# A change to a kernel

A Trainium2 kernel in Tile. Each change is traced through the code before it is run; then its result is given, and at the end why.

## The inputs

From the reference program:

~~~python
kernel_name = 'mk_adj_resnorm_d4_adj_512_c2cbe0'
~~~

The reference program's inputs, by name, type and shape:

~~~text
x: float32 [128, 128, 512]
adj: float32 [128, 128]
L0_gnn_weight: float32 [512, 512]
L0_gnn_bias: float32 [512]
L1_gnn_W: float32 [512, 512]
L1_gnn_a: float32 [1024, 1]
L1_gnn_beta: float32 [1]
L2_gnn_b: float32 [128]
L3_gnn_w_qkv: float32 [512, 1536]
L3_gnn_w_proj: float32 [512, 512]
L3_gnn_b_proj: float32 [512]
L3_gnn_ln_gamma: float32 [512]
L3_gnn_ln_beta: float32 [512]
~~~

## The kernel

This version passes the check below. Parts that the changes do not touch are left out, as marked.

~~~python
from contextlib import ExitStack
import concourse.bass as bass
import concourse.tile as tile
from concourse import mybir
from concourse._compat import with_exitstack
from concourse.masks import make_identity
F32 = mybir.dt.float32
AF = mybir.ActivationFunctionType
ALU = mybir.AluOpType
AX = mybir.AxisListType
PSUM = bass.MemoryType.PSUM
ENG = mybir.EngineType
P = 128
D = 512
K = D // P
G = 4
FIRST = 2
PAIRS = 6
SOON = (0, 4, 0, 4, 10, 0)
WHOLE = 2
KEPT = 8
ATTENDS = 2
RUN = 6
SECTION = 2
PACE = 0
EAGER = 8
H = 8
HD = D // H
S = 32
Q = P // S
ALPHA = 0.2
EPS = 1e-5
MASKED = -1e30
BUFS = {
    "ps": 8,
    "x": 12, "xr": 2, "yT": 4, "z": 1, "e": 1, "et": 1, "eT": 3, "t": 5, "xT": 1, "v": 4,
    "qkT": 2, "pt": 1,
}
LAST, AHEAD = 14, 4
DIRECT = 12
LATER = -0.1
LANDED = 4.0
MARGIN = 1.0
LAND, ROW_LAND = 2.0, 0.0053
B11, B21, B12, B22, T3, T2, T4 = range(7)
T1 = B12
BLOCKS = 7
A11, A12, A22, S1, S2, S3, S4 = range(7)
class Event:
    def __init__(self, count=1):
        self.left, self.at, self.chains = count, 0.0, []
class Plan:
    def __init__(self):
        self.free, self.requests = {}, []
        self.slots = {name: [0.0] * n for name, n in BUFS.items()}
        self.now = 0.0
    def use(self, engine, work, take=None, late=0.05, urgent=False, follow=False):
        names = take if callable(take) else lambda: (take,) if take else ()
        return engine, work, names, late, 0 if follow else 1 if urgent else 2
    def start(self, chain, rank):
        self.step({"chain": chain, "rank": rank, "ready": self.now}, None)
    def done(self, event, late=0.0):
        event.left -= 1
        event.at = max(event.at, self.now + late)
        if not event.left:
            for r in event.chains:
                r["ready"] = max(r["ready"], event.at)
                self.step(r, None)
    def give(self, slot):
        name, i = slot
        self.slots[name][i] = self.now
    def step(self, r, value):
        for want in iter(lambda: r["chain"].send(value), None):
# ... lines 74 to 83 left out
            r["ready"], value = max(r["ready"], want.at), None
    def at(self, r):
        engine, _, take, _, order = r["want"]
        early = min(MARGIN, r["ready"] / 20) if engine == "PE" and order else 0.0
        t = max(r["ready"] + early, self.free.get(engine, 0.0))
        for name, i in self.pick(take()):
            t = max(t, self.slots[name][i])
        return t
    def pick(self, names):
        picked = []
        for name in names:
            free = self.slots[name]
            picked.append(
                min(((name, i) for i in range(len(free)) if (name, i) not in picked),
                    key=lambda slot: free[slot[1]])
            )
        return picked
# ... lines 101 to 132 left out
):
    nc = tc.nc
    NB = x.shape[0]
    dram = ctx.enter_context(tc.tile_pool(name="dram", bufs=4, space=bass.MemoryType.DRAM))
    const = ctx.enter_context(tc.tile_pool(name="const", bufs=1))
    work = ctx.enter_context(tc.tile_pool(name="work", bufs=1))
    small = ctx.enter_context(tc.tile_pool(name="small", bufs=12))
    ps = ctx.enter_context(tc.tile_pool(name="ps", bufs=1, space=PSUM))
    plan = Plan()
    use, give, done = plan.use, plan.give, plan.done
    def buf(slot, *shape):
        return work.tile([P, *shape], F32, name="{}_{}".format(*slot))
    def bank(slot, *shape):
        p = ps.tile([P, D], F32, name="{}_{}".format(*slot))
        if len(shape) == 1:
            return p[:, : shape[0]]
        return p.rearrange("p (a b) -> p a b", a=shape[0])
    def rows(src, n):
        return bass.AP(tensor=src.tensor, offset=src.offset, ap=[[0, P], [1, n]])
    def mean_rstd(src):
        yield use("DVE", 1.02)
        st = small.tile([P, 6], F32, name="st")
        nc.vector.bn_stats(st, src)
        mv, ve = mean_var(st)
        return mv, (yield from root(ve))
    def mean_var(st):
        mv = small.tile([P, 2], F32, name="mv")
        nc.vector.bn_aggr(mv, st)
        ve = small.tile([P, 1], F32, name="ve")
        nc.vector.tensor_scalar(ve, mv[:, 1:2], EPS, None, op0=ALU.add)
        return mv, ve
    def root(ve, follow=False):
        yield use("POOL", 0.65, late=0.1, urgent=True, follow=follow)
        rstd = small.tile([P, 1], F32, name="rstd")
        nc.gpsimd.tensor_tensor(rstd, ve, neghalf, op=ALU.pow)
        return rstd
    def beside(chain, rank):
        event, result = Event(), []
        def run():
            result.append((yield from chain))
            done(event)
        plan.start(run(), rank)
        return event, result
    def layernorm_act(xb):
        mv, rstd = yield from mean_rstd(xb)
        yield use("DVE", 0.21)
        nmr = small.tile([P, 1], F32, name="nmr")
        nc.vector.tensor_scalar(nmr, mv[:, 0:1], rstd, -1.0, op0=ALU.mult, op1=ALU.mult)
        yield use("ACT", 0.81)
        nc.scalar.activation(xb, xb, AF.Identity, bias=nmr, scale=rstd)
    def layernorm_dve(xb):
        mv, rstd = yield from mean_rstd(xb)
        yield use("DVE", 0.67)
        nc.vector.tensor_scalar(xb, xb, mv[:, 0:1], rstd, op0=ALU.subtract, op1=ALU.mult)
    def layernorm_sums(xb, total):
        yield use("DVE", 0.2, follow=True)
        nm = small.tile([P, 1], F32, name="nm")
        nc.vector.tensor_scalar(nm, total, -1.0 / D, None, op0=ALU.mult)
        b_sq = yield use("ACT", 1.2, "t")
        squares = small.tile([P, 1], F32, name="squares")
# ... lines 193 to 196 left out
        ve = small.tile([P, 1], F32, name="ve")
# ... lines 198 to 200 left out
        nmr = small.tile([P, 1], F32, name="nmr")
        nc.scalar.activation(nmr, nm, AF.Identity, scale=rstd)
        nc.scalar.activation(xb, xb, AF.Identity, bias=nmr, scale=rstd)
    def pool_add(dst, other, event, after=None, work=1.4):
        if after:
            yield after
        yield use("POOL", work)
        nc.gpsimd.tensor_tensor(dst, dst, other, op=ALU.add)
        done(event)
    def product(slot, lhs, rhs):
        p = bank(slot, D)
        for k in range(K):
            nc.tensor.matmul(p, lhs(k), rhs(k), start=(k == 0), stop=(k == K - 1))
        return p
    def mixed(xb, nodes, first=False):
        b0, b1 = yield use("PE", 0.9, lambda: ("ps", "yT"), late=0.2)
        p = bank(b0, K, P)
        for k in range(K):
            nc.tensor.matmul(p[:, k, :], xb[:, k * P : (k + 1) * P], nodes, start=True, stop=True)
        yT = buf(b1, K, P)
# ... lines 221 to 234 left out
        nc.tensor.matmul(p, nodes, xb, start=True, stop=True)
# ... lines 236 to 241 left out
        yT = buf(b1, K, P)
        from_squares(yT, scratch)
        return yT, b1
    def to_squares(xt, bt):
        scratch = dram.tile([P, Q, P], F32, name="x_d", bufs=16)
        yield use("SP", 0.5, late=2.3)
        to_rows(xt, scratch)
        give(bt)
        return scratch
    def from_squares(dst, scratch):
        for a in range(Q):
            nc.sync.dma_start(
                dst[:, :, a * S : (a + 1) * S],
                scratch[a * S : (a + 1) * S].rearrange("r q (k s) -> (r q) k s", k=K),
            )
    def permuted(dst, src):
        for q in range(Q):
            nc.sync.dma_start(
                dst[q::Q], src[q * P : (q + 1) * P].rearrange("(k r) o -> r k o", r=S)
            )
    def to_rows(turned, scratch):
        nc.sync.dma_start(scratch, turned)
    def from_rows(dst, scratch):
        nc.sync.dma_start(dst, scratch.rearrange("(a r) c f -> (r c) a f", a=Q))
    ident = const.tile([P, P], F32, name="ident")
    make_identity(nc, ident)
    neghalf = const.tile([P, 1], F32, name="neghalf")
    nc.gpsimd.memset(neghalf, -0.5)
    eps = const.tile([P, 1], F32, name="eps")
    nc.gpsimd.memset(eps, EPS)
    adj_sb = const.tile([P, P], F32, name="adj_sb")
    adjT = const.tile([P, P], F32, name="adjT")
    adj_cols = const.tile([P, Q, S], F32, name="adj_cols")
    ident_cols = const.tile([P, Q, S], F32, name="ident_cols")
    maskb = const.tile([P, P], F32, name="maskb")
    beta_id = const.tile([P, P], F32, name="beta_id")
    wa_rows = const.tile([P, 2, D], F32, name="wa_rows")
    beta1_sb = const.tile([P, 1], F32, name="beta1_sb")
    b2_sb = const.tile([P, 1], F32, name="b2_sb")
    w0_sb = const.tile([P, K, D], F32, name="w0_sb")
    w1_sb = const.tile([P, K, D], F32, name="w1_sb")
    wqkv_sb = const.tile([P, K, 3 * D], F32, name="wqkv_sb")
    wsum_sb = const.tile([P, 3, 3, 2, D // 2], F32, name="wsum_sb")
    wproj_sb = const.tile([P, K, D], F32, name="wproj_sb")
    bias0_sb = const.tile([P, D], F32, name="bias0_sb")
    bproj_sb = const.tile([P, D], F32, name="bproj_sb")
    gamma_sb = const.tile([P, D], F32, name="gamma_sb")
    beta3_sb = const.tile([P, D], F32, name="beta3_sb")
    xs, x_slot = {}, {}
    w0_nat, w0_slot, w0_left = [], [], [DIRECT]
    loaded = [Event() for _ in range(NB)]
    adj_in, adj_ready, bias0_in, w1_in = (Event() for _ in range(4))
    w0_chunk = [Event() for _ in range(K)]
    scalars_in, w0_in, w3_in, wa_ready, w3_ready = (Event() for _ in range(5))
    queue = [LAND]
    def landing(event, rows_of_2k):
        queue[0] = max(queue[0], plan.now + LAND) + rows_of_2k * ROW_LAND
        done(event, queue[0] - plan.now)
    def load(i, engine="SP", queue=nc.sync):
        x_slot[i] = yield use(engine, 0.5, "x")
        xs[i] = buf(x_slot[i], D)
        queue.dma_start(xs[i], x[i])
        landing(loaded[i], P)
    def matrix(dst, src):
        nc.sync.dma_start(dst, src.rearrange("(k p) o -> p k o", p=P))
    def loads():
        yield use("SP", 0.4)
        nc.sync.dma_start(adj_sb, adj)
        landing(adj_in, P // 4)
        yield from load(0, "ACT", nc.scalar)
        w0_slot.append((yield use("SP", 0.0, "qkT")))
        w0_nat.append(
            buf(w0_slot[0], G, 2 * K, P).rearrange("p b c n -> p (b c n)")[:, : K * D].rearrange(
                "p (k o) -> p k o", k=K
            )
        )
        for k in range(K):
            yield use("SP", 0.4)
            nc.sync.dma_start(w0_nat[0][:, k, :], w0[k * P : (k + 1) * P])
            landing(w0_chunk[k], P)
        yield from load(1)
        yield use("SP", 0.4)
        nc.sync.dma_start(bias0_sb, rows(bias0, D))
        landing(bias0_in, P)
        for i in range(2, 4):
            yield from load(i)
        slot = yield use("SP", 1.0, "pt")
        matrix(w1_sb, w1)
        a_sb = buf(slot, H, P).rearrange("p (s k) f -> p s (k f)", s=2)
        nc.sync.dma_start(a_sb, rows(a, 2 * D).rearrange("p (s f) -> p s f", s=2))
        landing(w1_in, (K + 2) * P)
        plan.start(logit_rows(a_sb, slot), 0)
        for i in range(4, 8):
            yield from load(i)
        yield use("SP", 2.0)
        permuted(w0_sb, w0)
        landing(w0_in, K * P)
        yield use("SP", 1.0)
        nc.sync.dma_start(beta1_sb, rows(beta1, 1))
        nc.sync.dma_start(
            b2_sb, bass.AP(tensor=b2.tensor, offset=b2.offset, ap=[[1, P], [1, 1]])
        )
        landing(scalars_in, 2 * P)
        for i in range(8, 12):
            yield from load(i)
        yield use("SP", 2.5)
        permuted(wqkv_sb, w_qkv)
        matrix(wproj_sb, w_proj)
        for dst, src in ((bproj_sb, b_proj), (gamma_sb, gamma), (beta3_sb, beta3)):
            nc.sync.dma_start(dst, rows(src, D))
        landing(w3_in, (4 * K + 3) * P)
        plan.start(weight_sums(), 0)
        for i in range(12, NB):
            yield from load(i)
    idle = []
    def fill(n):
        for i in range(n):
            nc.tensor.transpose(idle[0][:, i % K, :], ident, ident)
    def adjacency():
        b0 = yield use("PE", 2.0, "ps")
        idle.append(bank(b0, K, P))
        fill(10)
        yield adj_in
        b1 = yield use("PE", 0.3, "ps", late=0.2, urgent=True)
        p = bank(b1, K, P)
        nc.tensor.transpose(p[:, 0, :], adj_sb, ident)
# ... lines 368 to 370 left out
        give(b1)
        done(adj_ready)
        give(b0)
        yield scalars_in
# ... lines 375 to 383 left out
        )
    def weight(section, name):
        half, q = D // 2, section * D
        if name in (S1, S2, S4):
            return wsum_sb[:, section, (S1, S2, S4).index(name)]
        k, o = {A11: (0, 0), A12: (2, 0), S3: (0, half), A22: (2, half)}[name]
        return wqkv_sb[:, k : k + 2, q + o : q + o + half]
    def weight_sums():
        yield w3_in
        yield use("POOL", 6.0)
        nc.gpsimd.tensor_scalar(
            wqkv_sb[:, :, :D], wqkv_sb[:, :, :D], HD**-0.5, None, op0=ALU.mult
        )
        for s in range(3):
            for out, a, b, op in (
                (S1, S3, A22, ALU.add), (S2, S1, A11, ALU.subtract),
                (S3, A11, S3, ALU.subtract), (S4, A12, S2, ALU.subtract),
            ):
                yield use("POOL", 1.4)
                nc.gpsimd.tensor_tensor(weight(s, out), weight(s, a), weight(s, b), op=op)
        done(w3_ready)
    def logit_rows(a_sb, slot):
        yield w1_in
        wa = const.tile([P, K, 2], F32, name="wa")
        for s in range(2):
            for k in range(K):
# ... lines 410 to 414 left out
                give(b_s)
        give(slot)
        for s in range(2):
            b0 = yield use("PE", 0.5, "ps", late=0.2, urgent=True)
            p = bank(b0, K, P)
            for k in range(K):
                nc.tensor.transpose(p[:, k, :], wa[:, k, s : s + 1].to_broadcast([P, P]), ident)
            yield use("DVE", 0.7, urgent=True)
            nc.vector.tensor_copy(wa_rows[:, s, :], p.rearrange("p k f -> p (k f)"))
            give(b0)
        done(wa_ready)
    class Group:
        def __init__(self, first, size):
            self.first, self.size, self.half = first, size, size // 2
            self.s = small.tile([P, G, 2], F32, name="s")
            self.logits = [Event(2) for _ in range(size // 2)]
            self.attention = [Event() for _ in range(size // 2)]
            self.summed, self.qk = Event(), Event(8)
            self.squared = [Event() for _ in range(size)]
            self.valued = [Event(2) for _ in range(2)]
            self.rows, self.attended, self.scored = ([Event() for _ in range(size)] for _ in range(3))
            self.heads, self.o, self.sc, self.scratch = {}, {}, {}, {}
            self.eT, self.xT, self.qkT, self.v, self.slot, self.left = {}, None, None, {}, {}, {}
        def read(self, name, of):
            self.left[name] = self.left.get(name, of) - 1
            if not self.left[name]:
                give(self.slot[name])
    def early(i):
        return i - AHEAD if i >= NB - LAST else i
    sizes = [2] * FIRST + [G] * ((NB - 2 * (FIRST + PAIRS)) // G) + [2] * PAIRS
    firsts = [sum(sizes[:g]) for g in range(len(sizes))]
    group_of = [g for g, size in enumerate(sizes) for _ in range(size)]
    groups = {}
    def soon(g):
        return SOON[g - len(sizes)] if g >= len(sizes) - len(SOON) else 0
    def group(i):
        g = group_of[i]
        if g not in groups:
            first, size = firsts[g], sizes[g]
            gr = groups[g] = Group(first, size)
            rank = first - soon(g)
            for h in range(size // 2):
                plan.start(attention1(gr, h), early(first + 2 * h))
            plan.start(gather(gr), first)
            for s in range(3):
                plan.start(section(gr, s), rank + SECTION + (LATER if s == 2 else s / K))
            plan.start(tiled(gr, None, range(size)), rank)
            for b in range(0, size, ATTENDS):
                bs = tuple(range(b, min(b + ATTENDS, size)))
                for bs in (bs,) if g < len(sizes) - 1 else tuple((b,) for b in bs):
                    plan.start(attend(gr, bs), first)
        return groups[g]
    def attention1(gr, h):
        yield gr.logits[h]
# ... lines 469 to 471 left out
        st = small.tile([P, 2, Q, S // Q], F32, name="s2", bufs=4)
        nc.vector.transpose(
            st.rearrange("p i c u -> p i u c"),
            s[:, 2 * h : 2 * h + 2, 1:2, None].to_broadcast([P, 2, S // Q, Q]),
        )
        row = dram.tile([2 * Q, Q, S // Q], F32, name="s_d")
        yield use("SP", 0.5, late=2.0)
        nc.sync.dma_start(
            row.rearrange("j a u -> a j u"), st[::S].rearrange("p i c u -> p (i c) u")
        )
        bz = yield use("SP", 0.5, "z", late=2.2)
        z = buf(bz, 2, P)
        nc.sync.dma_start(
            z, row.rearrange("j a u -> (j a u)")[None, :].to_broadcast([P, 2 * P]).rearrange(
                "p (i f) -> p i f", i=2
            ),
        )
        be = yield use("DVE", 2.1, "e", urgent=True)
        nc.vector.tensor_tensor(
            z, z, s[:, 2 * h : 2 * h + 2, 0:1].to_broadcast([P, 2, P]), op=ALU.add
        )
        e = buf(be, 2, P)
        nc.vector.scalar_tensor_tensor(e, z, ALPHA, z, op0=ALU.mult, op1=ALU.max)
        give(bz)
        nc.vector.tensor_tensor(
            e, e, adj_cols.rearrange("p c r -> p (c r)")[:, None, :].to_broadcast([P, 2, P]),
            op=ALU.mult,
        )
        nmx = small.tile([P, 2], F32, name="nmx")
        nc.vector.tensor_reduce(nmx, e, axis=AX.X, op=ALU.max, negate=True)
        yield use("ACT", 1.2)
        sums = small.tile([P, 2], F32, name="sums")
        for i in range(2):
# ... lines 505 to 507 left out
            )
        bt = yield use("DVE", 1.5, "et")
        rs = small.tile([P, 2], F32, name="rs")
        nc.vector.reciprocal(rs, sums)
        et = buf(bt, Q, 2, S)
        for i in range(2):
            nc.vector.scalar_tensor_tensor(
                e[:, i, :], e[:, i, :], rs[:, i : i + 1], beta_id, op0=ALU.mult, op1=ALU.add
            )
            nc.vector.transpose(et[:, :, i, :], e[:, i, :].rearrange("p (c r) -> p c r", c=Q))
        give(be)
        scratch = dram.tile([P, Q, 2 * S], F32, name="e_d")
        yield use("SP", 0.5, late=2.0)
        to_rows(et.rearrange("p c i s -> p c (i s)"), scratch)
        give(bt)
        gr.slot[h] = yield use("SP", 0.5, "eT", late=3.8)
        eT = buf(gr.slot[h], Q, 2 * S)
        from_rows(eT, scratch)
        gr.eT[h] = eT.rearrange("p a (i s) -> p i a s", i=2)
        done(gr.attention[h])
    def gather(gr):
        n = gr.half * P
        for b in range(gr.size):
            yield gr.squared[b]
        landed = Event(gr.size)
        for b in range(gr.size):
            got = yield use("SP", 2.0, lambda: () if gr.xT else ("xT",))
            if gr.xT is None:
                gr.slot["xT"] = got
                gr.xT = buf(got, BLOCKS, 2, G // 2 * P)
            j, at = b // gr.half, b % gr.half * P
            from_squares(
                gr.xT[:, 2 * j : 2 * j + 2, :, at : at + P].rearrange("p b k n -> p (b k) n"),
                gr.scratch.pop(b),
            )
            done(landed, LANDED)
        yield landed
        yield w3_ready
        for out, a, b in ((T3, B22, B12), (T1, B12, B11), (T2, B22, T1), (T4, B21, T2)):
            yield use("POOL", 0.1 + 0.65 * gr.half)
            nc.gpsimd.tensor_tensor(
                gr.xT[:, out, :, :n], gr.xT[:, a, :, :n], gr.xT[:, b, :, :n], op=ALU.subtract
            )
        done(gr.summed)
    def section(gr, s):
        yield gr.summed
        half, n = gr.half, gr.half * P
        time = (0.9, 0.9, 0.86)[s] if half == 1 else 1.71
        wide = 2 * n
        def multiply(p, w, block, first=False, final=False):
            w, t = weight(s, w), gr.xT[:, block]
            for j in range(half if s == 2 else 2):
                for k in range(2):
                    if s == 2:
                        to = p[:, j * D // 2 : (j + 1) * D // 2]
                        lhs, rhs = t[:, k, j * P : (j + 1) * P], w[:, k, :]
                    else:
                        to = p[:, j * n : (j + 1) * n]
                        lhs, rhs = w[:, k, j * P : (j + 1) * P], t[:, k, :n]
                    nc.tensor.matmul(
                        to, lhs, rhs, start=first and j == 0 and k == 0,
                        stop=final and k == 1, skip_group_check=True,
                    )
            gr.read("xT", 7 * 3)
        def into(t, i, j):
            if s == 2:
                shape = lambda x: x.rearrange("p (b f) -> p b f", b=half)
                return shape(t), gr.v[j][:, :half, i * D // 2 : (i + 1) * D // 2]
            dst = gr.qkT[:, j * half : (j + 1) * half, s * K + 2 * i : s * K + 2 * i + 2, :]
            return t.rearrange("p (c b n) -> p c b n", c=2, b=half), dst.rearrange(
                "p b c n -> p c b n"
            )
        def finished(j):
            done(gr.valued[j] if s == 2 else gr.qk)
        def pieces(*tiles):
            if s != 1:
                return [tiles]
            return [
                tuple(
                    t[:, c].rearrange("p b (c r) -> p b c r", c=Q) if t is tiles[-1]
                    else t[:, c].rearrange("p b (r c) -> p b c r", c=Q)
                    for t in tiles
                )
                for c in range(2)
            ]
        def kept(p, event, held):
            slot = yield use("ACT", 0.6 if half == 2 else 0.38, "t", urgent=True)
            held += [slot, buf(slot, D)[:, :wide]]
            nc.scalar.copy(held[1], p)
            done(event)
        def keep(p):
            event, held = Event(), []
            plan.start(kept(p, event, held), gr.first)
            return event, held
        def added(p, kept, i, j, event):
            yield kept[0]
            yield use("DVE", (0.69 if half == 2 else 0.42) + (0.15 if s == 1 else 0), urgent=True)
            src, dst = into(p, i, j)
            other, _ = into(kept[1][1], i, j)
            for a, b, c in pieces(src, other, dst):
                nc.vector.tensor_tensor(c, a, b, op=ALU.add)
            give(kept[1][0])
            finished(j)
            done(event)
        def add(p, kept, i, j):
            event = Event()
            plan.start(added(p, kept, i, j, event), gr.first)
            return event
        def release(event, bank):
            yield event
            give(bank)
        extra = {2: ("v", "v")}.get(s, ())
        if s < 2 and gr.qkT is None:
            extra = ("qkT",)
        names = ("ps",) + extra
        got = yield use("PE", time, lambda: names[:1] if s < 2 and gr.qkT else names, late=0.2)
        if not isinstance(got[0], str):
            if s == 2:
                for j in range(2):
                    gr.slot["v", j] = got[1 + j]
                    gr.v[j] = buf(got[1 + j], 2, D)
            else:
                gr.slot["qkT"] = got[1]
                gr.qkT = buf(got[1], G, 2 * K, P)
            got = got[0]
        bx = got
        x = bank(bx, D)[:, :wide]
        multiply(x, A11, B11, True)
        m1 = keep(x)
        bz = yield use("PE", time, "ps", late=0.2)
        z = bank(bz, D)[:, :wide]
        multiply(z, A12, B21, True, True)
        plan.start(release(add(z, m1, 0, 0), bz), gr.first)
        yield m1[0]
        yield use("PE", time, late=0.2)
        multiply(x, S2, T2)
        u2 = keep(x)
        by = yield use("PE", time, "ps", late=0.2)
        y = bank(by, D)[:, :wide]
        multiply(y, S3, T3, True)
        yield u2[0]
        yield use("PE", time, late=0.2)
        multiply(x, S1, T1)
        u4 = keep(x)
        c22 = add(y, u4, 1, 1)
        yield u4[0]
        yield use("PE", time, late=0.2)
        multiply(x, S4, B22, final=True)
        def last(bx):
            yield use("ACT", (0.6 if half == 2 else 0.38) + (0.2 if s == 1 else 0), urgent=True)
            for a, c in pieces(*into(x, 0, 1)):
                nc.scalar.copy(c, a)
            give(bx)
            finished(1)
        plan.start(last(bx), gr.first)
        yield c22
        yield use("PE", time, late=0.2)
        multiply(y, A22, T4, final=True)
        plan.start(release(add(y, u2, 1, 0), by), gr.first)
    def tiled(gr, before, bs):
        yield gr.qk
        waiting = list(range(before.size)) if before else []
        for b in waiting:
            yield before.rows[b]
        now, later = bs[:3], bs[3:]
        slots = yield use(
            "PE", 0.25 + 0.87 * len(now) + (0.15 if waiting else 0),
            lambda: ("ps", "ps") * len(now), late=0.0, urgent=True,
        )
        for b in now:
            score(gr, b, slots[:2])
            slots = slots[2:]
        for n, b in enumerate(now):
            done(gr.scored[b], 0.15 - 0.87 * (len(now) - 1 - n))
        for b in later:
            slots = yield use("PE", 0.87, lambda: ("ps", "ps"), late=0.0, follow=True)
            score(gr, b, slots)
            done(gr.scored[b], 0.15)
        for b in waiting:
            slot = yield use("PE", 0.87, "ps", late=0.0, follow=True)
            attends(before, (b,), [slot])
    def score(gr, b, slots):
        p = [bank(slot, K, P) for slot in slots]
        for c in range(K):
            for j in range(2):
                rws = slice(j * HD, (j + 1) * HD)
                nc.tensor.matmul(
                    p[j][:, c, :], gr.qkT[rws, b, c, :], gr.qkT[rws, b, K + c, :],
                    start=True, stop=True,
                )
        gr.sc[b] = p, slots
    def attend(gr, bs):
        for b in bs:
            yield gr.rows[b]
        slots = yield use(
            "PE", 0.25 + 0.87 * len(bs), lambda: ("ps",) * len(bs), late=0.0, urgent=True
        )
        attends(gr, bs, slots if len(bs) > 1 else [slots])
    def attends(gr, bs, slots):
        for b, slot in zip(bs, slots):
            v, prT = gr.heads.pop(b)
            p = bank(slot, K, P)
            for c in range(K):
                for j in range(2):
                    nc.tensor.matmul(
                        p[j * HD : (j + 1) * HD, c, :],
                        v[:, (2 * c + j) * HD : (2 * c + j + 1) * HD],
                        prT[:, j * K + c], start=True, stop=True,
                    )
            gr.read("qkT", gr.size)
            gr.o[b] = p, slot, v
        for n, b in enumerate(bs):
            done(gr.attended[b], 0.2 - 0.87 * (len(bs) - 1 - n))
    def features(xt, bt, gr, b):
        gr.scratch[b] = yield from to_squares(xt, bt)
        done(gr.squared[b])
    def spill(i, xb, biased, kept, spilled):
        yield biased
        yield use("SP", 0.5, late=2.5)
        nc.sync.dma_start(kept, xb)
        give(x_slot[i])
        done(spilled)
    def fetch(i, kept, spilled, fetched):
        yield spilled
        x_slot[i] = yield use("SP", 0.5, "xr", late=3.0)
        xs[i] = buf(x_slot[i], D)
        nc.sync.dma_start(xs[i], kept)
        done(fetched)
    def batch(i):
        yield loaded[i]
        gr, xb = group(i), xs[i]
        if group_of[i] >= RUN:
            yield groups[group_of[i] - RUN].summed
        paced = Event(0)
        paced.at = (i - EAGER) * PACE
        yield paced
        b = i - gr.first
        h = b // 2
        yield adj_ready
        direct = i < DIRECT
        yT, by = yield from mixed(xb, adjT, i == 0) if direct else mixed_rows(xb, adjT)
        biased = Event()
        plan.start(pool_add(xb, bias0_sb, biased, bias0_in), i)
        yield w0_chunk[1] if direct else w0_in
        bp = yield use("PE", 3.44, "ps", late=0.2)
        w = w0_nat[0] if direct else w0_sb
        p = product(bp, lambda k: yT[:, k, :], lambda k: w[:, k, :])
        w0_left[0] -= direct
        if direct and not w0_left[0]:
            give(w0_slot[0])
        give(by)
        yield biased
        yield use("DVE", 0.69, urgent=True)
        total = small.tile([P, 1], F32, name="total")
# ... lines 762 to 776 left out
        yT, by = yield from mixed(xb, gr.eT[h][:, b % 2])
# ... lines 778 to 785 left out
        nc.vector.scalar_tensor_tensor(xb, p, 0.0, xb, op0=ALU.max, op1=ALU.add)
        give(bp)
        yield use("DVE", 0.8)
        total = small.tile([P, 1], F32, name="total")
# ... lines 790 to 793 left out
        yield from layernorm_sums(xb, total)
        bp = yield use("PE", 0.87, "ps", late=0.2, urgent=True)
        p = bank(bp, D)
        nc.tensor.matmul(p, adjT, xb, start=True, stop=True)
        yield use("DVE", 0.69, urgent=True)
        mx = small.tile([P, 1], F32, name="mx")
        nc.vector.tensor_reduce(mx, p, axis=AX.X, op=ALU.max)
# ... lines 801 to 804 left out
        nc.scalar.activation(xb, xb, AF.Identity, bias=mx)
        yield from layernorm_dve(xb)
        yield i
        bt = yield use("DVE", 0.71, "t")
        xt = buf(bt, Q, P)
        nc.vector.transpose(xt.rearrange("p q f -> p (q f)"), xb)
        plan.start(features(xt, bt, gr, b), i)
        biased = Event()
        plan.start(pool_add(xb, beta3_sb, biased), i)
        fetched = biased
        spilled = Event()
        if i < NB - KEPT:
            kept = dram.tile([P, D], F32, name="x_s", bufs=24)
            plan.start(spill(i, xb, biased, kept, spilled), i)
        yield gr.scored[b]
        sc, slots = gr.sc.pop(b)
        pr = gr.qkT[:, b]
        for j in range(2):
            yield use("DVE", 0.69, urgent=True)
            nc.vector.tensor_tensor(
                pr[:, j * K : (j + 1) * K], sc[j], maskb[:, None, :].to_broadcast([P, K, P]),
                op=ALU.add,
            )
            give(slots[j])
        yield use("DVE", 1.22)
        nmx = small.tile([P, H], F32, name="nmx3")
        nc.vector.tensor_reduce(nmx, pr, axis=AX.X, op=ALU.max, negate=True)
        sums = small.tile([P, H], F32, name="sums3")
        if i >= NB - WHOLE:
            yield use("DVE", 1.25)
            nc.vector.tensor_tensor(
                pr, pr, nmx[:, :, None].to_broadcast([P, H, P]), op=ALU.add
            )
            yield use("ACT", 1.1)
            nc.scalar.activation(pr, pr, AF.Exp)
            yield use("DVE", 1.22)
            nc.vector.tensor_reduce(sums, pr, axis=AX.X, op=ALU.add)
        else:
            for j in range(H):
                yield use("ACT", 0.58)
                nc.scalar.activation(
                    pr[:, j, :], pr[:, j, :], AF.Exp, bias=nmx[:, j : j + 1],
                    accum_out=sums[:, j : j + 1],
                )
        yield use("DVE", 1.5)
        rs = small.tile([P, H], F32, name="rs3")
        nc.vector.reciprocal(rs, sums)
        nc.vector.tensor_tensor(pr, pr, rs[:, :, None].to_broadcast([P, H, P]), op=ALU.mult)
        bt = yield use("DVE", 1.24, "pt")
        pt = buf(bt, Q, H, S)
        nc.vector.transpose(
            pt.rearrange("p c h s -> p h c s"), pr.rearrange("p h (c r) -> p h c r", c=Q)
        )
        scratch = dram.tile([P, Q, H * S], F32, name="p_d", bufs=8)
        yield use("SP", 0.5, late=2.8)
        to_rows(pt.rearrange("p c h s -> p c (h s)"), scratch)
        give(bt)
        yield use("SP", 0.5, late=4.0)
        prT = pr.rearrange("p h n -> p (h n)")
        from_rows(prT.rearrange("p (a f) -> p a f", a=Q), scratch)
        prT = prT.rearrange("p (a h s) -> p h a s", a=Q, h=H)
        j = b // gr.half
        yield gr.valued[j]
        gr.heads[b] = gr.v[j][:, b % gr.half], prT
        done(gr.rows[b])
        yield gr.attended[b]
        if i < NB - KEPT:
            fetched = Event()
            plan.start(fetch(i, kept, spilled, fetched), i)
        p, ba, v = gr.o.pop(b)
        yield use("ACT", 0.6, urgent=True)
        oT = v.rearrange("p (k n) -> p k n", k=K)
        nc.scalar.copy(oT, p)
        give(ba)
        yield from (last if i == NB - 1 else usual)(
            i, oT, v, lambda: gr.read(("v", j), gr.half), fetched
        )
    def add_rows(o, fetched, i):
        yield fetched
        added = Event()
        plan.start(pool_add(xs[i], o, added), i)
        return added
    def usual(i, oT, o, release, fetched):
        bp = yield use("PE", 3.44, "ps", late=0.2)
        p = product(bp, lambda k: oT[:, k, :], lambda k: wproj_sb[:, k, :])
        yield use("DVE", 0.69, urgent=True)
        nc.vector.tensor_tensor(o, p, bproj_sb, op=ALU.add)
        give(bp)
        added = yield from add_rows(o, fetched, i)
        xb = xs[i]
        mv, rstd = yield from mean_rstd(o)
        yield added
        b_t1 = yield use("DVE", 1.9, "t")
        t1 = buf(b_t1, D)
        nc.vector.scalar_tensor_tensor(
            t1, o, mv[:, 0:1], gamma_sb, op0=ALU.subtract, op1=ALU.mult
        )
        total = small.tile([P, 1], F32, name="total")
# ... lines 903 to 911 left out
    def last(i, oT, v, release, biased):
        xb = xs[i]
        halves = [slice(h * D // 2, (h + 1) * D // 2) for h in range(2)]
        st = small.tile([P, 2, 6], F32, name="st2", bufs=1)
        multiplied, added = [Event() for _ in halves], Event(2)
        banks = []
        def multiply():
            for h, columns in enumerate(halves):
                bp = yield use("PE", 1.72, "ps", late=0.0, follow=h > 0)
                p = bank(bp, D // 2)
                for k in range(K):
                    nc.tensor.matmul(
                        p, oT[:, k, :], wproj_sb[:, k, columns], start=(k == 0), stop=(k == K - 1)
                    )
                banks.append((p, bp))
                done(multiplied[h], 0.2)
            release()
        plan.start(multiply(), i)
        bo, o = None, None
        for h, columns in enumerate(halves):
            yield multiplied[h]
            p, bp = banks[h]
            got = yield use("DVE", 0.85, lambda: () if o else ("yT",), late=0.0, follow=True)
            if o is None:
                bo, o = got, buf(got, D)
            nc.vector.tensor_tensor(o[:, columns], p, bproj_sb[:, columns], op=ALU.add)
            nc.vector.bn_stats(st[:, h], o[:, columns])
            give(bp)
            plan.start(pool_add(xb[:, columns], o[:, columns], added, biased, 0.7), i)
        yield use("DVE", 0.35, late=0.0, follow=True)
        mv, ve = mean_var(st)
        rooted, rstd = beside(root(ve, follow=True), i)
        b_t1 = yield use("DVE", 0.76, "t", late=0.0, follow=True)
        t1 = buf(b_t1, D)
        nc.vector.scalar_tensor_tensor(
            t1, o, mv[:, 0:1], gamma_sb, op0=ALU.subtract, op1=ALU.mult
        )
        yield rooted
        yield added
        yield use("DVE", 1.8, late=0.0, follow=True)
        nc.vector.scalar_tensor_tensor(xb, t1, rstd[0], xb, op0=ALU.mult, op1=ALU.add)
        give(b_t1)
        give(bo)
        st = small.tile([P, 6], F32, name="st")
        nc.vector.bn_stats(st, xb)
        mv, ve = mean_var(st)
        rstd = yield from root(ve, follow=True)
        for h in range(2):
            yield use("DVE", 0.3, late=0.0, follow=True)
            nc.vector.tensor_scalar(
                xb[:, halves[h]], xb[:, halves[h]], mv[:, 0:1], rstd,
                op0=ALU.subtract, op1=ALU.mult,
            )
            plan.start(store_half(i, xb, halves[h]), i)
    def store_half(i, xb, columns):
        yield use("SP", 0.5)
        nc.sync.dma_start(out[i, :, columns], xb[:, columns])
# ... lines 969 to 976 left out
_INS = [
# ... lines 978 to 980 left out
def kernel(**inputs):
# ... lines 982 to 986 left out
    for name in _INS:
        arr = np.ascontiguousarray(inputs[name])
        arrays[f"in_{name}"] = arr
        args.append(
            nc.dram_tensor(f"in_{name}", arr.shape, mybir.dt.from_np(arr.dtype), kind="ExternalInput").ap()
        )
    res = nc.dram_tensor("out_0", inputs["x"].shape, F32, kind="ExternalOutput").ap()
# ... lines 994 to 998 left out
~~~

## The check

Each version is built for the chip and then run in the instruction-level simulator with its race detector on. The run must end, and the outputs must be finite and agree with the reference within bounds. A version can fail by a data race, a semaphore race, a deadlock, NaN or inf, wrong values, a read of memory that it has not written, or a refusal by the build. The simulator fills memory that was never written with NaN and refuses most reads of bytes that still belong to an earlier tile. Tile gives a tile its slot at its first write; tiles of one tag take their slots in the order in which the code first writes them, while other ready work may be reordered; a deadlock over slots is found when the kernel is built.

## Change 1, to the kernel above

~~~diff
--- before.py
+++ after.py
@@ -21,7 +21,7 @@
 KEPT = 8
 ATTENDS = 2
 RUN = 6
-SECTION = 2
+SECTION = 12
 PACE = 0
 EAGER = 8
 H = 8
@@ -33,18 +33,18 @@
 MASKED = -1e30
 BUFS = {
     "ps": 8,
-    "x": 12, "xr": 2, "yT": 4, "z": 1, "e": 1, "et": 1, "eT": 3, "t": 5, "xT": 1, "v": 4,
-    "qkT": 2, "pt": 1,
+    "x": 10, "xr": 2, "yT": 4, "z": 1, "e": 1, "et": 1, "eT": 3, "t": 5, "xT": 2, "v": 4,
+    "qk": 4, "pt": 1,
 }
 LAST, AHEAD = 14, 4
 DIRECT = 12
-LATER = -0.1
+LATER = 4
 LANDED = 4.0
 MARGIN = 1.0
 LAND, ROW_LAND = 2.0, 0.0053
-B11, B21, B12, B22, T3, T2, T4 = range(7)
-T1 = B12
-BLOCKS = 7
+B11, B21, B12, B22, T3 = range(5)
+T2, T4, T1 = B11, B21, B12
+BLOCKS = 5
 A11, A12, A22, S1, S2, S3, S4 = range(7)
 class Event:
     def __init__(self, count=1):
@@ -136,7 +136,7 @@
     dram = ctx.enter_context(tc.tile_pool(name="dram", bufs=4, space=bass.MemoryType.DRAM))
     const = ctx.enter_context(tc.tile_pool(name="const", bufs=1))
     work = ctx.enter_context(tc.tile_pool(name="work", bufs=1))
-    small = ctx.enter_context(tc.tile_pool(name="small", bufs=12))
+    small = ctx.enter_context(tc.tile_pool(name="small", bufs=8))
     ps = ctx.enter_context(tc.tile_pool(name="ps", bufs=1, space=PSUM))
     plan = Plan()
     use, give, done = plan.use, plan.give, plan.done
@@ -309,9 +309,9 @@
         nc.sync.dma_start(adj_sb, adj)
         landing(adj_in, P // 4)
         yield from load(0, "ACT", nc.scalar)
-        w0_slot.append((yield use("SP", 0.0, "qkT")))
+        w0_slot.append((yield use("SP", 0.0, "qk")))
         w0_nat.append(
-            buf(w0_slot[0], G, 2 * K, P).rearrange("p b c n -> p (b c n)")[:, : K * D].rearrange(
+            buf(w0_slot[0], 2, 2 * K, P).rearrange("p b c n -> p (b c n)").rearrange(
                 "p (k o) -> p k o", k=K
             )
         )
@@ -429,12 +429,20 @@
             self.s = small.tile([P, G, 2], F32, name="s")
             self.logits = [Event(2) for _ in range(size // 2)]
             self.attention = [Event() for _ in range(size // 2)]
-            self.summed, self.qk = Event(), Event(8)
+            self.landed, self.qk = Event(size), Event(8)
+            self.have = {t: Event() for t in (T1, T2, T3, T4)}
+            self.used = {t: Event(3) for t in (B11, B21)}
             self.squared = [Event() for _ in range(size)]
             self.valued = [Event(2) for _ in range(2)]
             self.rows, self.attended, self.scored = ([Event() for _ in range(size)] for _ in range(3))
             self.heads, self.o, self.sc, self.scratch = {}, {}, {}, {}
-            self.eT, self.xT, self.qkT, self.v, self.slot, self.left = {}, None, None, {}, {}, {}
+            self.eT, self.xT, self.slot, self.left = {}, None, {}, {}
+            self.qkT, self.v = [], []
+        def at(self, tiles, b):
+            return tiles[b // 2][:, b % 2]
+        def pair(self, tiles, j):
+            first = j * self.half
+            return tiles[first // 2][:, first % 2 : first % 2 + self.half]
         def read(self, name, of):
             self.left[name] = self.left.get(name, of) - 1
             if not self.left[name]:
@@ -457,7 +465,9 @@
                 plan.start(attention1(gr, h), early(first + 2 * h))
             plan.start(gather(gr), first)
             for s in range(3):
-                plan.start(section(gr, s), rank + SECTION + (LATER if s == 2 else s / K))
+                plan.start(
+                    section(gr, s, groups.get(g - 1)), rank + SECTION + (LATER if s == 2 else s / K)
+                )
             plan.start(tiled(gr, None, range(size)), rank)
             for b in range(0, size, ATTENDS):
                 bs = tuple(range(b, min(b + ATTENDS, size)))
@@ -479,7 +489,7 @@
         nc.sync.dma_start(
             row.rearrange("j a u -> a j u"), st[::S].rearrange("p i c u -> p (i c) u")
         )
-        bz = yield use("SP", 0.5, "z", late=2.2)
+        bz = yield use("SP", 0.5, "z", late=3.4)
         z = buf(bz, 2, P)
         nc.sync.dma_start(
             z, row.rearrange("j a u -> (j a u)")[None, :].to_broadcast([P, 2 * P]).rearrange(
@@ -517,7 +527,7 @@
             nc.vector.transpose(et[:, :, i, :], e[:, i, :].rearrange("p (c r) -> p c r", c=Q))
         give(be)
         scratch = dram.tile([P, Q, 2 * S], F32, name="e_d")
-        yield use("SP", 0.5, late=2.0)
+        yield use("SP", 0.5, late=2.6)
         to_rows(et.rearrange("p c i s -> p c (i s)"), scratch)
         give(bt)
         gr.slot[h] = yield use("SP", 0.5, "eT", late=3.8)
@@ -529,7 +539,6 @@
         n = gr.half * P
         for b in range(gr.size):
             yield gr.squared[b]
-        landed = Event(gr.size)
         for b in range(gr.size):
             got = yield use("SP", 2.0, lambda: () if gr.xT else ("xT",))
             if gr.xT is None:
@@ -540,17 +549,24 @@
                 gr.xT[:, 2 * j : 2 * j + 2, :, at : at + P].rearrange("p b k n -> p (b k) n"),
                 gr.scratch.pop(b),
             )
-            done(landed, LANDED)
-        yield landed
-        yield w3_ready
-        for out, a, b in ((T3, B22, B12), (T1, B12, B11), (T2, B22, T1), (T4, B21, T2)):
-            yield use("POOL", 0.1 + 0.65 * gr.half)
+            done(gr.landed, LANDED)
+        yield gr.landed
+        for out, a, b, when, t in (
+            (T3, B22, B12, None, T3), (T1, B12, B11, None, T1),
+            (B11, B22, T1, gr.used[B11], T2), (B21, B21, B11, gr.used[B21], T4),
+        ):
+            if when:
+                yield when
+            yield use("POOL", 0.1 + 0.65 * gr.half, urgent=True)
             nc.gpsimd.tensor_tensor(
                 gr.xT[:, out, :, :n], gr.xT[:, a, :, :n], gr.xT[:, b, :, :n], op=ALU.subtract
             )
-        done(gr.summed)
-    def section(gr, s):
-        yield gr.summed
+            done(gr.have[t], 0.1)
+    def section(gr, s, before):
+        yield gr.landed
+        yield w3_ready
+        for event in before.scored if before else ():
+            yield event
         half, n = gr.half, gr.half * P
         time = (0.9, 0.9, 0.86)[s] if half == 1 else 1.71
         wide = 2 * n
@@ -569,11 +585,13 @@
                         stop=final and k == 1, skip_group_check=True,
                     )
             gr.read("xT", 7 * 3)
+            if first and block in gr.used:
+                done(gr.used[block], 0.1)
         def into(t, i, j):
             if s == 2:
                 shape = lambda x: x.rearrange("p (b f) -> p b f", b=half)
-                return shape(t), gr.v[j][:, :half, i * D // 2 : (i + 1) * D // 2]
-            dst = gr.qkT[:, j * half : (j + 1) * half, s * K + 2 * i : s * K + 2 * i + 2, :]
+                return shape(t), gr.pair(gr.v, j)[:, :, i * D // 2 : (i + 1) * D // 2]
+            dst = gr.pair(gr.qkT, j)[:, :, s * K + 2 * i : s * K + 2 * i + 2, :]
             return t.rearrange("p (c b n) -> p c b n", c=2, b=half), dst.rearrange(
                 "p b c n -> p c b n"
             )
@@ -616,19 +634,14 @@
         def release(event, bank):
             yield event
             give(bank)
-        extra = {2: ("v", "v")}.get(s, ())
-        if s < 2 and gr.qkT is None:
-            extra = ("qkT",)
-        names = ("ps",) + extra
-        got = yield use("PE", time, lambda: names[:1] if s < 2 and gr.qkT else names, late=0.2)
-        if not isinstance(got[0], str):
-            if s == 2:
-                for j in range(2):
-                    gr.slot["v", j] = got[1 + j]
-                    gr.v[j] = buf(got[1 + j], 2, D)
-            else:
-                gr.slot["qkT"] = got[1]
-                gr.qkT = buf(got[1], G, 2 * K, P)
+        tiles, name = (gr.v, "v") if s == 2 else (gr.qkT, "qk")
+        got = yield use(
+            "PE", time, lambda: ("ps",) + (() if tiles else (name,) * (gr.size // 2)), late=0.2
+        )
+        if not tiles:
+            for m, slot in enumerate(got[1:]):
+                gr.slot[name, m] = slot
+                tiles.append(buf(slot, 2, D) if s == 2 else buf(slot, 2, 2 * K, P))
             got = got[0]
         bx = got
         x = bank(bx, D)[:, :wide]
@@ -639,13 +652,16 @@
         multiply(z, A12, B21, True, True)
         plan.start(release(add(z, m1, 0, 0), bz), gr.first)
         yield m1[0]
+        yield gr.have[T2]
         yield use("PE", time, late=0.2)
         multiply(x, S2, T2)
         u2 = keep(x)
+        yield gr.have[T3]
         by = yield use("PE", time, "ps", late=0.2)
         y = bank(by, D)[:, :wide]
         multiply(y, S3, T3, True)
         yield u2[0]
+        yield gr.have[T1]
         yield use("PE", time, late=0.2)
         multiply(x, S1, T1)
         u4 = keep(x)
@@ -661,6 +677,7 @@
             finished(1)
         plan.start(last(bx), gr.first)
         yield c22
+        yield gr.have[T4]
         yield use("PE", time, late=0.2)
         multiply(y, A22, T4, final=True)
         plan.start(release(add(y, u2, 1, 0), by), gr.first)
@@ -688,11 +705,12 @@
             attends(before, (b,), [slot])
     def score(gr, b, slots):
         p = [bank(slot, K, P) for slot in slots]
+        qk = gr.at(gr.qkT, b)
         for c in range(K):
             for j in range(2):
                 rws = slice(j * HD, (j + 1) * HD)
                 nc.tensor.matmul(
-                    p[j][:, c, :], gr.qkT[rws, b, c, :], gr.qkT[rws, b, K + c, :],
+                    p[j][:, c, :], qk[rws, c, :], qk[rws, K + c, :],
                     start=True, stop=True,
                 )
         gr.sc[b] = p, slots
@@ -714,7 +732,7 @@
                         v[:, (2 * c + j) * HD : (2 * c + j + 1) * HD],
                         prT[:, j * K + c], start=True, stop=True,
                     )
-            gr.read("qkT", gr.size)
+            gr.read(("qk", b // 2), 2)
             gr.o[b] = p, slot, v
         for n, b in enumerate(bs):
             done(gr.attended[b], 0.2 - 0.87 * (len(bs) - 1 - n))
@@ -723,13 +741,13 @@
         done(gr.squared[b])
     def spill(i, xb, biased, kept, spilled):
         yield biased
-        yield use("SP", 0.5, late=2.5)
+        yield use("SP", 0.5, late=3.5)
         nc.sync.dma_start(kept, xb)
         give(x_slot[i])
         done(spilled)
     def fetch(i, kept, spilled, fetched):
         yield spilled
-        x_slot[i] = yield use("SP", 0.5, "xr", late=3.0)
+        x_slot[i] = yield use("SP", 0.5, "xr", late=4.2)
         xs[i] = buf(x_slot[i], D)
         nc.sync.dma_start(xs[i], kept)
         done(fetched)
@@ -737,7 +755,7 @@
         yield loaded[i]
         gr, xb = group(i), xs[i]
         if group_of[i] >= RUN:
-            yield groups[group_of[i] - RUN].summed
+            yield groups[group_of[i] - RUN].landed
         paced = Event(0)
         paced.at = (i - EAGER) * PACE
         yield paced
@@ -818,7 +836,7 @@
             plan.start(spill(i, xb, biased, kept, spilled), i)
         yield gr.scored[b]
         sc, slots = gr.sc.pop(b)
-        pr = gr.qkT[:, b]
+        pr = gr.at(gr.qkT, b)
         for j in range(2):
             yield use("DVE", 0.69, urgent=True)
             nc.vector.tensor_tensor(
@@ -856,16 +874,16 @@
             pt.rearrange("p c h s -> p h c s"), pr.rearrange("p h (c r) -> p h c r", c=Q)
         )
         scratch = dram.tile([P, Q, H * S], F32, name="p_d", bufs=8)
-        yield use("SP", 0.5, late=2.8)
+        yield use("SP", 0.5, late=4.0)
         to_rows(pt.rearrange("p c h s -> p c (h s)"), scratch)
         give(bt)
-        yield use("SP", 0.5, late=4.0)
+        yield use("SP", 0.5, late=4.6)
         prT = pr.rearrange("p h n -> p (h n)")
         from_rows(prT.rearrange("p (a f) -> p a f", a=Q), scratch)
         prT = prT.rearrange("p (a h s) -> p h a s", a=Q, h=H)
         j = b // gr.half
         yield gr.valued[j]
-        gr.heads[b] = gr.v[j][:, b % gr.half], prT
+        gr.heads[b] = gr.at(gr.v, b), prT
         done(gr.rows[b])
         yield gr.attended[b]
         if i < NB - KEPT:
@@ -877,7 +895,7 @@
         nc.scalar.copy(oT, p)
         give(ba)
         yield from (last if i == NB - 1 else usual)(
-            i, oT, v, lambda: gr.read(("v", j), gr.half), fetched
+            i, oT, v, lambda: gr.read(("v", b // 2), 2), fetched
         )
     def add_rows(o, fetched, i):
         yield fetched
~~~

### Trace

1. The hunks, in order.
- Constants: `SECTION` 12 and `LATER` 4 (ranks of the section chains).
- `BUFS`: `x` 12 to 10, `xT` 1 to 2, `qkT` (2) becomes `qk` (4).
- Blocks: `T2, T4, T1 = B11, B21, B12`, `BLOCKS` 5.
- Pool `small`: 12 to 8 buffers.
- `loads`: `w0_nat` now sits in a `qk` slot.
- `Group`: `landed`, `have`, `used`, lists `qkT` and `v`, helpers `at` and `pair`.
- `group`: passes the previous group to `section`.
- `attention1`, `spill`, `fetch`, `p_d` traffic: larger `late` figures.
- `gather`: differences in place, gated by `used`. `section`: waits on `landed`, `w3_ready`, `before.scored`, `have[...]`.
- `score`, `attends`, `batch`: index by `b // 2`; the `RUN` wait is on `landed`.

2. Space. Work tiles before, in KiB: x 24, xr 4, yT 8, z, e, et 3, eT 3, t 10, xT 14, v 16, qkT 32, pt 4, so 118. After: x 20, xT 2 x 10 = 20, qk 4 x 8 = 32, the rest equal, so 120, which is +2048 bytes. Named constants are 81,408 bytes in the 0.5 KiB-and-up tiles (w0, w1, wproj 24 KiB, wqkv 24, wsum 18, three rows 6, wa_rows 4, seven 0.5 KiB squares), plus a few tiny ones. 122,880 + 81,408 = 204,288, against about 212,992 usable as the Trainium skill gives it for SBUF. `small` loses 4 buffers on each of at least 16 printed tags. At a 32-byte slot that is at least 2048 bytes back, so the total does not grow past the passing one. At smaller slots the whole pool is only a few KiB.

3. `w0_nat` in a `qk` slot. `buf(w0_slot[0], 2, 2 * K, P)` is 2 x 8 x 128 = 2048 floats, and K x D = 4 x 512 = 2048. The rearrange to `"p (k o) -> p k o"` fits exactly, so dropping the slice is right. The slot returns when `w0_left` reaches 0.

4. Differences in place. Order: T3 = B22 - B12 into block 4; T1 = B12 - B11 into block 2; then B11 = B22 - T1 after `gr.used[B11]`; then B21 = B21 - B11 after `gr.used[B21]`. Could a product still need the old B11? Only `multiply(x, A11, B11, True)` reads it, once for each of three sections, and each calls `done(gr.used[block], 0.1)`: 3 for `Event(3)`. B21 is counted the same way by `multiply(z, A12, B21, True, True)`. `multiply(y, S3, T3, True)` has block 4, not in `used`. The keys of `have` are 2, 0, 4, 1, all distinct, and every S-product waits on its own. `gr.read("xT", 7 * 3)` still counts 7 products in 3 sections. The arithmetic is unchanged.

5. Indices. For half 2, `pair(tiles, j)` has first = 0 or 2, tile 0 or 1, slice 0:2. For half 1, first = 0 or 1, tile 0, slice 0:1 or 1:2. `at(tiles, 3)` is tile 1, column 1. `gr.size // 2` slots are 2 or 1, matching. `read(("qk", b // 2), 2)` and `read(("v", b // 2), 2)` each get two batches. `got` is a list of slots whenever tiles are missing, and `got[0]` becomes the bank.

6. Could the sections block each other? Section 0 holds bank x while `have[T2]` waits for section 2, which needs `v` slots. Those come back as earlier batches end, through `attends` and `usual`, which use other banks. `before.scored` keeps group g+1 back until g is scored, so at most section 2 of g (2 banks) and three of g+1 (2 each) hold 8; the holders of both x and y can finish on DVE and ACT alone. No cycle shows in the printed lines; `run` is left out.

7. `x` 12 to 10. Which lines release an `x` slot early on? `spill` does: `yield biased`, the DMA to `kept`, then `give(x_slot[i])`. The batch keeps `xb = xs[i]` in use until then, so nothing earlier can free it. The loads are one chain. Loads 0 to 3, then w1, then 4 to 7, then w0 and scalars, then `for i in range(8, 12): yield from load(i)`, and only afterwards `yield use("SP", 2.5)` with wqkv, wproj and the rows `(bproj_sb, b_proj), (gamma_sb, gamma), (beta3_sb, beta3)`.

8. By hand: loads 0 to 9 take all 10 slots. Load 10 asks for `x` and must wait for the first `give` from a spill. With 12 slots, loads 10 and 11 passed without any release and the `w3` step followed.

9. What does that first spill require? `spill` waits on `biased`, completed by `plan.start(pool_add(xb, beta3_sb, biased), i)`. `pool_add` is called here with `after=None`, so no event stands between it and the load of `beta3_sb`. For `bias0_sb` the call does pass `bias0_in`. The body emits `nc.gpsimd.tensor_tensor(dst, dst, other, op=ALU.add)` with other = `beta3_sb`.

10. Who writes `beta3_sb` first? Only the DMA in the `w3` step, which is behind loads 10 and 11 in the chain. So the first spill's add is traced before that DMA. Tile takes its dependencies from trace order, so the later DMA becomes a write after the read, and the add finds a constant that nothing has written.

11. Can the first batch get that far without `w3`? It needs `adj_ready`, `w0_chunk`, `bias0_in`, w1, the logit rows and `scalars_in`, all loaded before load 8. `w3_ready` is awaited only in `section`, after the features are made. So the early batches reach the add, and the chain resumes only after it. Is there another source of `x` slots? The batch tail frees slots only after attention, which needs `w3_ready`, so that cannot come first. The left-out lines in `batch` lie before uses of the same `xb`, and a second `give` there would conflict with the one in `spill`.

12. Remaining places. The larger `late` values alter the plan's clock, and through it the order in which the chains issue their work. `small` with 8 buffers: `nmx3` and `sums3` are held by batches with scores in a `qk` slot, at most 8. The `s` tile of group g follows g-8, while `RUN` holds g until g-6 has landed. Nothing certain arises there.

13. Weighing. The block aliasing and slot counts close. The cut of `x` to 10 puts the write of `beta3_sb` behind a spill whose add reads `beta3_sb`, on every schedule. The forecast is a read of unwritten memory. NaN in the output or a build-time complaint about that same read is the nearest alternative label.

Verdict before the run: it reads memory that it has not written, or goes out of bounds (chance of passing: 7 in 100).

### Result

The version read memory that it had not written, or went out of bounds.

~~~text
RuntimeError: Attempt to read data for sbuf tensor beta3_sb_95 (id: 26) accessed memory that's uninitialized
~~~

## Trying a fix

Steps 7 to 11 found this fault. The message's `beta3_sb_95` is the constant `beta3_sb` of step 9; its load follows loads 10 and 11, which need a slot from `spill`. The load must precede them, and the add needs an event ordering it afterwards.

~~~diff
--- before.py
+++ after.py
@@ -342,5 +342,6 @@
             b2_sb, bass.AP(tensor=b2.tensor, offset=b2.offset, ap=[[1, P], [1, 1]])
         )
-        landing(scalars_in, 2 * P)
+        nc.sync.dma_start(beta3_sb, rows(beta3, D))
+        landing(scalars_in, 3 * P)
         for i in range(8, 12):
             yield from load(i)
@@ -348,7 +349,7 @@
         permuted(wqkv_sb, w_qkv)
         matrix(wproj_sb, w_proj)
-        for dst, src in ((bproj_sb, b_proj), (gamma_sb, gamma), (beta3_sb, beta3)):
+        for dst, src in ((bproj_sb, b_proj), (gamma_sb, gamma)):
             nc.sync.dma_start(dst, rows(src, D))
-        landing(w3_in, (4 * K + 3) * P)
+        landing(w3_in, (4 * K + 2) * P)
         plan.start(weight_sums(), 0)
         for i in range(12, NB):
@@ -829,5 +830,5 @@
         plan.start(features(xt, bt, gr, b), i)
         biased = Event()
-        plan.start(pool_add(xb, beta3_sb, biased), i)
+        plan.start(pool_add(xb, beta3_sb, biased, scalars_in), i)
         fetched = biased
         spilled = Event()
~~~

The load of `beta3_sb` is now traced before load 8, and each add of it waits for `scalars_in`, so no spill can read it unwritten. `bproj_sb`, `gamma_sb` and `wproj_sb` are read only after attention, which needs `w3_ready`. Space is unchanged. The remaining risk is a fault that the first one hid: a left-out line that the new block layout upsets. Chance of passing: 84 in 100.

The patched version passed the check.

The pass bears out the new load order; the event on the add was not tested alone, and the patched version was not run on a chip. It cures the fault and keeps `"x": 10`. In the plan, users of `scalars_in` now also wait for 128 more rows. `for i in range(8, 12)` could be mended too: the remaining weights still wait behind loads 10 and 11, which need releases. That `bproj_sb`, `gamma_sb` and `wproj_sb` are "read only after attention" holds in the printed lines and is a guess for the left-out ones.

## Why change 1 failed

The deciding rule comes from the code's emission order together with the message: in straight code such as this, a read emitted before the tile's only write finds bytes that the tile has not written, and a write emitted later cannot serve it.

A chip would be harmed too: by the code, the add takes whatever bytes are there, and the result is spilled and later fetched as the residual (not run).

The trace in hindsight. Steps 7 to 10 decided it. Steps 2, 4 and 6 hold false side statements, and none bears on the verdict. Step 2 counts three 2 KiB rows where the code has four (`bias0_sb`, `bproj_sb`, `gamma_sb`, `beta3_sb`), and step 4 says that every S-product waits on its own difference, while `multiply(x, S4, B22, final=True)` waits on none and reads a block that no difference overwrites. Step 6 says that the holders of both x and y can finish on DVE and ACT alone. They still have products to run on PE, and `yield gr.have[T4]` waits through `gr.used[B21]` for `multiply(z, A12, B21, True, True)` of all three sections, each of which needs a z bank. Its count of two banks for each section is not a bound either, since y is asked for without a wait for the release of z. Recounted: 118 and 120 KiB of work tiles hold, but the constants are 83,456 bytes and the sum 206,336, still below the limit of about 212,800. Steps 6 and 7 rested partly on the left-out `run` and parts of `batch`; step 2's total leaves the tiny tiles uncounted. The message settles that an early batch does reach the add before the write. The trace named no second fault. The patched version's pass also supports, in the simulator only, the in-place differences of step 4, and its build supports step 6's finding of no cycle over slots.

To carry over. When a pool's slot count is cut, look for literal loop bounds that relied on the old count, and check whether a constant's load in the same chain now waits for a release whose own work reads that constant.
